# A change to a kernel

A Trainium2 kernel in raw Bass. Each change is traced through the code before it is run; then its result is given, and at the end why.

## The inputs

From the reference program:

~~~python
kernel_name = 'mk_seq_preln_d2_jaxref_r4_ba83b3'
~~~

The reference program's inputs, by name, type and shape:

~~~text
L0_attn_x: float32 [8, 512, 256]
L0_attn_Wq: float32 [256, 256]
L0_attn_Aq: float32 [256, 8]
L0_attn_Bq: float32 [8, 256]
L0_attn_Wk: float32 [256, 256]
L0_attn_Ak: float32 [256, 8]
L0_attn_Bk: float32 [8, 256]
L0_attn_Wv: float32 [256, 256]
L0_attn_Av: float32 [256, 8]
L0_attn_Bv: float32 [8, 256]
L0_attn_Wp: float32 [256, 256]
L0_ffn_gate_w: float32 [8, 256]
L0_ffn_gate_bank: float32 [8, 256, 512]
L0_ffn_up_bank: float32 [8, 256, 512]
L0_ffn_down_bank: float32 [8, 512, 256]
L1_attn_W_in: float32 [3072, 256]
L1_attn_b_in: float32 [3072]
L1_attn_W_out: float32 [256, 1024]
L1_attn_b_out: float32 [256]
L1_ffn_w_gate: float32 [704, 256]
L1_ffn_w_up: float32 [704, 256]
L1_ffn_w_down: float32 [256, 704]
~~~

## The kernel

This version passes the check below. Parts that the changes do not touch are left out, as marked.

~~~python
from contextlib import ExitStack
import math
import numpy as np
import concourse.bass as bass
from concourse import mybir
from concourse.alu_op_type import AluOpType as ALU
ACT = mybir.ActivationFunctionType
AX = mybir.AxisListType
F32, F16, BF16 = mybir.dt.float32, mybir.dt.float16, mybir.dt.bfloat16
I32, U32 = mybir.dt.int32, mybir.dt.uint32
P = 128
B, T, D = 8, 512, 256
N_TOK = B * T
N_TILES = N_TOK // P
QT = T // P
C = D // P
HEADS = 16
GROUP_TILES = ((0, 1), (2,), (3,))
GROUP_COLS = [sum((i + 1) * P for i in g) for g in GROUP_TILES]
GROUPS = len(GROUP_TILES) * HEADS
# ... lines 21 to 27 left out
W1_SCALE = 64.0
V_SCALE = 16.0
E, H0 = 8, 512
W_SCALE = 16.0
SLOTS = N_TOK // P + E - 1
RAW_RING = 2
L1_PARTS = (SLOTS - 7) // 2
GU_LEN, DN_LEN = 2 * D // P * H0, H0 // P * D
H1 = 704
# ... lines 37 to 44 stand in the diff
    def add(self, k=1):
        self.n += k
    def enter(self, trip):
        self.trip, self.mark = trip, self.n
    def leave(self, trips):
        assert self.n - self.mark == self.per, (self.n - self.mark, self.per)
        self.n, self.trip = self.mark + self.per * trips, None
    def value(self, back=0):
        v = self.n - back
        return v if self.trip is None else self.trip * self.per + v
def wait(eng, sem, value):
    if isinstance(value, int) and value <= 0:
        return
    eng.wait_ge(sem, value)
# ... lines 59 to 74 left out
def attention0(block, x_sb, stats, consts, w, sem, sb, banks, lags, at):
    LAG_M, LAG_S = lags
    LAG_WA, LAG_WV = 0, 1
    AT_1, AT_V, AT_XT, AT_0, AT_PV, AT_OUT, AT_OT, AT_YT, AT_PROJ = at
    PV_KT = ((0,), (1,), (2, 3))
    DH, HC = DH0, 8
    CHUNKS, QUADS = HEADS // HC, HEADS // 4
# ... lines 82 to 88 left out
    S, ST, MT, W, ob = banks[0:2], banks[2:4], banks[4], banks[5:7], banks[7]
    ident_f, ident_b, mask = consts["ident_f"], consts["ident_b"], consts["mask"]
# ... lines 91 to 93 left out
    stack = sb("stack0", [P, 4, 2 * T], BF16)
    xn = sb("xn0", [P, 2, D], F32)
    xnT = sb("xnT0", [P, 2, C, T], F16)
    probT = sb("probT0", [P, 2, 4, T_AT[3]], F32)
    one = sb("one0", [P, 1], F32)
    neg_max = sb("neg_max0", [P, 2, QT], F32)
    max_parts = sb("max_parts0", [P, 2, QT, TERMS0 + 2], BF16)
    oT = sb("oT0", [P, T], F32)
    y = sb("y0", [P, 2, QT, P], F32)
    yT = sb("yT0", [P, 2, CHUNKS, T], F16)
    rsum = sb("rsum0", [P, QT * 4], F32)
    parts = sb("parts", [P, 2, 16, 3, DH], BF16)
    rest = sb("rest", [P, 2, 16, DH], F32)
    s_scores = sem("scores_ready")
# ... lines 108 to 112 left out
    s_exp = sem("probsT_ready")
    s_pv = sem("quad_pv_ready")
# ... lines 115 to 132 left out
    def work(k, last):
        out = []
        nxt = [] if last else [1]
        h, r = divmod(k, 3)
        if 0 <= k < GROUPS and r == 0:
            out += [("stack", 0, h + 1)] if h + 1 < HEADS else [("stack", 1, 0) for _ in nxt]
        out += [("piece", 0, 1, p) for p, at_ in enumerate(AT_1) if at_ == k]
        out += [("values", 0, j) for j, at_ in enumerate(AT_V) if at_ == k]
        for _ in nxt:
            out += [("xT", 1, j) for j, at_ in enumerate(AT_XT) if at_ == k]
            out += [("piece", 1, 0, p) for p, at_ in enumerate(AT_0) if at_ == k]
        out += [("oT", 0, c) for c in range(QUADS) if k == 12 * c + AT_OT]
        out += [("yT", 0, c) for c, at_ in enumerate(AT_YT) if at_ == k]
        out += [("proj", 0, i) for i, at_ in enumerate(AT_PROJ) if at_ == k]
        return out
    assert AT_PROJ[-1] - GROUPS < AT_YT[0]
    TAIL = AT_PROJ[-1] + 1 + LAG_WV
# ... lines 150 to 160 left out
    def run(eng, prologue, slot, tallies, next_batch=lambda: None):
# ... lines 162 to 175 left out
    def _(pe):
        work_banks = Banks()
        def scores(b, h, g):
            G = b * GROUPS + 3 * h + g
            if g == 0:
                wait(pe, s_stev[h % 2], b * (HEADS // 2) + h // 2 + 1)
            wait(pe, s_max, G - 1)
            off = 0
            for i in GROUP_TILES[g]:
                L = (i + 1) * P
                out = S[(3 * h + g) % 2][:, off:off + L]
                pe.matmul(out, stack[0:K0, h % 4, i * P:(i + 1) * P], stack[0:K0, h % 4, T:T + L], start=True, stop=False)
                last = pe.matmul(out[:, L - P:L], ident_b[:, :], mask[:, :], start=False, stop=True)
                off += L
            last.then_inc(s_scores, 1)
# ... lines 191 to 198 left out
        def scores_by_key(b, h, r):
            G = b * GROUPS + 3 * h + r
            if r == 0:
                wait(pe, s_rows, b * HEADS + h + 1)
            wait(pe, s_exp, G - 1)
            off = 0
# ... lines 205 to 211 left out
        def pv(b, c, part):
            Q = b * QUADS + c
            if part == 0:
                wait(pe, s_oT, Q)
            wait(pe, s_exp, 12 * Q + 10 + part)
            wait(pe, s_v, b * QT + PV_KT[part][-1] + 1)
            for kt in PV_KT[part]:
                for j in range(4):
                    last = pe.matmul(ob[32 * j:32 * j + VW, kt * P:T], v_stage[:, c // 2, kt, 4 * (c % 2) + j, :],
                                     probT[:, c % 2, j, KT_AT[kt]:KT_AT[kt] + KT_COLS[kt]],
                                     start=kt == 0, stop=kt == QT - 1, tile_position=(0, 32 * j))
            if part == 2:
                last.then_inc(s_pv, 1)
        taken = [None, None]
        def fill(cur, off, kind, *a):
# ... lines 227 to 276 left out
            else:
                i, = a
                wait(pe, s_yT, (b + 1) * CHUNKS)
# ... lines 280 to 296 left out
        def slot(cur, off, k, last):
            b = cur + off
            if k < GROUPS:
                scores(b, k // 3, k % 3)
            if 0 <= k - LAG_S < GROUPS:
                scores_by_key(b, (k - LAG_S) // 3, (k - LAG_S) % 3)
            h, r = divmod(k - LAG_M, 3)
            if r == 0 and 0 <= h < HEADS:
                transpose_max(b, h)
            for kind, ahead, *a in work(k, last):
                fill(cur, off + ahead, kind, *a)
            for part, at_ in enumerate(AT_PV):
                c, r = divmod(k - at_, 12)
                if r == 0 and 0 <= c < QUADS:
                    pv(b, c, part)
        run(pe, prologue, slot, [work_banks.t], next_batch)
    @block.scalar
    def _(act):
        work_banks = Banks()
        def exp(b, h, r):
            wait(act, s_scT, b * GROUPS + 3 * h + r + 1)
            if r == 0:
                wait(act, s_pv, b * QUADS + h // 4 - 1)
            act.activation(probT[:, (h // 4) % 2, h % 4, T_AT[r]:T_AT[r + 1]],
                           ST[(3 * h + r) % 2][:, 0:T_AT[r + 1] - T_AT[r]], ACT.Exp).then_inc(s_exp, 1)
        def put_max(b, h):
            wait(act, s_maxT, b * HEADS + h + 1)
            act.activation(stack[TERMS0:TERMS0 + 2, h % 4, 0:T], MT[TERMS0:TERMS0 + 2, :], ACT.Copy).then_inc(s_rows, 1)
        def take_out(b, c):
            Q = b * QUADS + c
            wait(act, s_pv, Q + 1)
            wait(act, s_y, Q)
            act.activation(oT[:, :], ob[:, :], ACT.Copy).then_inc(s_oT, 1)
        def take(kind, b, *a):
            bank, n = work_banks.next(kind)
            if kind == "stack":
                h, = a
                if h % 2 == 0:
                    wait(act, s_st, b * HEADS + h + 1)
                    wait(act, s_scT, 3 * (b * HEADS + h - 3))
                    act.activation(stack[0:K0, h % 4, :], W[bank][:, :].bitcast(BF16)[0:K0, :], ACT.Copy).then_inc(s_stev[0], 1)
            elif kind == "xT":
                j, = a
                wait(act, s_fill, n)
                act.activation(xnT[:, 0, :, j * P:(j + 1) * P],
                               W[bank][:, 0:D].rearrange("p (c n) -> p c n", c=C), ACT.Copy).then_inc(s_xnTh, 1)
            elif kind == "piece":
                half, p = a
                m = b * 8 + half * 4 + p
                wait(act, s_fill, n)
                wait(act, s_piece, m - 1)
                act.activation(parts[:, p % 2, :, 0, :],
                               W[bank][:, 0:256].rearrange("p (h d) -> p h d", d=DH), ACT.Copy,
                               scale=1.0 / W0_SCALE).then_inc(s_ph, 1)
            elif kind == "values":
                j, = a
                wait(act, s_fill, n)
                wait(act, s_pv, b * QUADS)
                act.activation(v_stage[:, :, j, :, 0:DH], W[bank][:, 0:256].rearrange("p (f h d) -> p f h d", f=2, d=DH),
                               ACT.Copy, scale=1.0 / W0_SCALE).then_inc(s_v, 1)
            elif kind == "yT":
                c, = a
                wait(act, s_fill, n)
                act.activation(yT[:, 0, c, :], W[bank][:, :], ACT.Copy).then_inc(s_yTh, 1)
# ... lines 361 to 366 left out
        def slot(cur, off, k, last):
            b = cur + off
            h, r = divmod(k - LAG_M, 3)
            if r == 0 and 0 <= h < HEADS and h % 2:
                put_max(b, h)
            if 0 <= k - LAG_S < GROUPS:
                exp(b, (k - LAG_S) // 3, (k - LAG_S) % 3)
            c, r = divmod(k - AT_OUT, 12)
            if r == 0 and 0 <= c < QUADS:
                take_out(b, c)
            for kind, ahead, *a in work(k - LAG_WA, last):
                take(kind, b + ahead, *a)
        run(act, prologue, slot, [work_banks.t])
    @block.vector
    def _(dve):
        work_banks = Banks()
        def row_max(b, h, g):
            G = b * GROUPS + 3 * h + g
            wait(dve, s_scores, G + 1)
            off = 0
            for i in GROUP_TILES[g]:
                L = (i + 1) * P
                last = dve.tensor_reduce(neg_max[:, h % 2, i:i + 1], S[(3 * h + g) % 2][:, off:off + L], AX.X, ALU.max, negate=True)
                off += L
            last.then_inc(s_max, 1)
        def split_max(b, h):
# ... lines 393 to 396 left out
            dve.tensor_copy(hi_, neg_max[:, h % 2, :]).then_inc(s_maxp, 1)
            wait(dve, s_maxp, 2 * H + 1)
            dve.tensor_tensor(max_parts[:, h % 2, :, TERMS0 + 1], neg_max[:, h % 2, :], hi_, ALU.subtract).then_inc(s_maxp, 1)
        def put_max(b, h):
            wait(dve, s_maxT, b * HEADS + h + 1)
            dve.tensor_copy(stack[TERMS0:TERMS0 + 2, h % 4, 0:T], MT[TERMS0:TERMS0 + 2, :]).then_inc(s_rows, 1)
        def take(kind, b, *a):
# ... lines 404 to 424 left out
            elif kind == "yT":
                c, = a
                wait(dve, s_yTh, b * CHUNKS + c + 1)
                dve.tensor_tensor(yT[:, 1, c, :], W[bank][:, :], yT[:, 0, c, :], ALU.subtract).then_inc(s_yT, 1)
            elif kind == "oT":
# ... lines 430 to 433 left out
                dve.reciprocal(rsum[:, :].rearrange("p (i j) -> p i j", j=4), o[:, :, :, DH]).then_inc(s_rs, 1)
                wait(dve, s_rs, Q + 1)
                wait(dve, s_yT, b * CHUNKS + c // 2 - 1)
                half = (c % 2) * 4 * DH
                dve.tensor_tensor(y[:, (c // 2) % 2, :, half:half + 4 * DH].rearrange("p i (j d) -> p i j d", d=DH),
                                  o[:, :, :, 0:DH],
                                  rsum[:, :].rearrange("p (i j) -> p i j", j=4).unsqueeze(3).to_broadcast([P, QT, 4, DH]),
# ... lines 441 to 457 left out
        def prologue():
            for j in range(QT):
                normalize(0, j)
                take("xT", 0, j)
            for p in range(PIECES):
                take("piece", 0, 0, p)
            take("stack", 0, 0)
        def slot(cur, off, k, last):
            b = cur + off
            if k < GROUPS:
                row_max(b, k // 3, k % 3)
                if k % 3 == 2:
                    split_max(b, k // 3)
            h, r = divmod(k - LAG_M, 3)
            if r == 0 and 0 <= h < HEADS and h % 2 == 0:
                put_max(b, h)
            if k + 1 in AT_XT and not last:
                normalize(b + 1, AT_XT.index(k + 1))
            for kind, ahead, *a in work(k - LAG_WV, last):
                take(kind, b + ahead, *a)
        run(dve, prologue, slot, [work_banks.t])
    @block.gpsimd
    def _(pool):
# ... lines 481 to 493 left out
        def take(b, half, p):
            m = b * 2 * PIECES + half * PIECES + p
            wait(pool, s_taken, m + 1)
            r, q = rest[:, p % 2, :, :], parts[:, p % 2, :, :, :]
            own(first_copy(q[:, :, 1, :], r))
            own(pool.tensor_tensor(q[:, :, 2, :], r, q[:, :, 1, :], ALU.subtract))
            wait(pool, s_st, b * HEADS - HEADS + 8 * half + 8)
            qs = q_stage[:, half, p, :, 0:TERMS0].rearrange("p h (t d) -> p h t d", d=DH)
            ks = k_stage[:, half, p, :, 0:TERMS0].rearrange("p h (t d) -> p h t d", d=DH)
            put = first_copy
            for dst, src, n_parts in ((0, 0, 3), (3, 0, 2), (5, 0, 1)):
                put(qs[:, :, dst:dst + n_parts, :], q[:, 0:8, src:src + n_parts, :])
                put = copy
            for dst, part, times in ((0, 0, 3), (3, 1, 2), (5, 2, 1)):
                fin = copy(ks[:, :, dst:dst + times, :], q[:, 8:16, part:part + 1, :].to_broadcast([P, 8, times, DH]))
            fin.then_inc(s_piece, 1)
        def prologue():
            pool.memset(one[:, :], 1.0).then_inc(s_const, 1)
            pool.wait_ge(s_const, 1)
            for half in range(2):
                vs = v_stage[:, half, :, :, :].rearrange("p t h d -> p (t h) d")
                pool.memset(vs[:, :, DH:DH + 1], 1.0)
                pool.memset(vs[:, :, DH + 1:VW], 0.0)
                for stage, table, row in ((q_stage, w["alibi_q"], 0.0), (k_stage, w["alibi_k"], 1.0)):
                    pool.memset(stage[:, half, :, :, TERMS0:TERMS0 + 2].rearrange("p t h o -> p (t h) o"), row)
                    last = copy(stage[:, half, :, :, TERMS0 + 2:K0], table[:, :, 8 * half:8 * half + 8, :])
            last = pool.memset(max_parts[:, :, :, 0:TERMS0].rearrange("p r t o -> p (r t) o"), 0.0)
            last.then_inc(s_const, 1)
            for p in range(PIECES):
                take(0, 0, p)
        def slot(cur, off, k, last):
            b = cur + off
            for kind, ahead, *a in work(k - LAG_WV, last):
                if kind == "piece":
# ... lines 528 to 541 stand in the diff
    TERMS = ((0, 0), (0, 1), (1, 0))
    v_stage = sb("v_stage1", [P, 2, QT, 8, 130], F16)
# ... lines 544 to 553 stand in the diff
    v_buf = sb("v_buf", [P, 2, 512], F32)
    t_buf = sb("t_buf", [P, 2, T], F32)
    t_sw = sb("t_swapped", [P, 2, T], F32)
    rope = sb("rope", [P, 4, T], F32)
    z_hi = sb("rope_hi", [P, 4, T], F16)
    z_lo = sb("rope_lo", [P, 4, T], F16)
    w_out = sb("w_out_parts1", [P, 2, CHUNKS, D], F16)
    out_raw = yT[:, :, :, :].rearrange("p a c n -> p (a c n)").bitcast(F32)[:, 0:CHUNKS * D].rearrange("p (c n) -> p c n", n=D)
    s_scores = sem("scores_ready")
    s_max = sem("max_ready")
    s_exp = sem("probs_ready")
    s_pt = sem("probsT_ready")
    s_hi = sem("probs_hi_ready")
    s_lo = sem("probs_lo_ready")
    s_pv = sem("pv_ready")
# ... lines 569 to 585 left out
    s_yT = sem("yT_ready")
    s_proj = sem("x_updated")
    s_const = sem("stages_prepared")
    s_xs = sem("xn_step")
    s_raw = sem("out_weights_loaded")
    s_wout = sem("out_weights_split")
    def work(k, last):
        out = []
        nxt = [] if last else [1]
# ... lines 595 to 663 stand in the diff
                    wait(pe, s_v, b * 2 * QT + (h // 8 + 1) * QT)
            wait(pe, s_lo, G + 1)
            off = 0
            for i in GROUP_TILES[g]:
                o = ob[h % 2][:, i * OW:(i + 1) * OW]
                for kt in range(i + 1):
                    hi, lo = p_hi[g][:, h % 2, off:off + P], p_lo[g][:, h % 2, off:off + P]
                    off += P
                    v = v_stage[:, h // 8, kt, h % 8, :]
                    pe.matmul(o, hi, v[:, 0:65], start=kt == 0, stop=False)
                    pe.matmul(o, hi, v[:, 65:130], start=False, stop=False)
                    last = pe.matmul(o, lo, v[:, 0:65], start=False, stop=kt == i)
            last.then_inc(s_pv, 1)
        taken = [None, None]
        def fill(b, kind, *a):
# ... lines 679 to 689 left out
            elif kind == "qk":
# ... lines 691 to 693 left out
                for n, (x, w_, c) in enumerate(terms):
# ... lines 695 to 697 left out
            elif kind == "V":
# ... lines 699 to 701 left out
                for n, (x, w_, c) in enumerate(terms):
# ... lines 703 to 706 left out
            elif kind == "yT":
                c, = a
                wait(pe, s_y, b * HEADS + HC * (c + 1))
                for i in range(QT):
                    last = pe.transpose(out[:, i * P:(i + 1) * P], y[:, c % 2, i, :], ident_f[:, :])
                taken[bank] = (s_yT, b * CHUNKS + c + 1)
            else:
# ... lines 714 to 716 left out
                wait(pe, s_yT, (b + 1) * CHUNKS)
                terms = [(y_, w_, c) for y_, w_ in TERMS for c in range(CHUNKS)]
                for n, (y_, w_, c) in enumerate(terms):
                    last = pe.matmul(out[:, 0:D], yT[:, y_, c, i * P:(i + 1) * P], w_out[:, w_, c, :],
                                     start=n == 0, stop=n == len(terms) - 1)
                taken[bank] = (s_proj, b * QT + i + 1)
            last.then_inc(s_fill, 1)
        def prologue():
            pe.wait_ge(s_const, 1)
            for j in range(QT):
                fill(0, "xT", j)
            for p in range(2):
                for t in range(2):
                    fill(0, "qk", t, p)
# ... lines 731 to 742 stand in the diff
    @block.scalar
# ... lines 744 to 763 stand in the diff
                j, = a
                wait(act, s_fill, n)
                act.activation(xnT[:, b % 2, :, :, j * P:(j + 1) * P].rearrange("p a c n -> p (a c) n"),
                               W[bank][:, :].bitcast(F16)[:, 0:2 * D].rearrange("p (k n) -> p k n", n=P),
                               ACT.Copy).then_inc(s_xnT, 1)
            elif kind == "qk":
                t, p = a
                wait(act, s_fill, n)
                wait(act, s_sw, 16 * 4 * (unit(b, t, p) // 2))
                act.activation(t_buf[:, t, :], W[bank][:, :], ACT.Identity, scale=1.0 / W1_SCALE,
                               bias=w["bias_qk"][:, 0, t * PAIRS + p:t * PAIRS + p + 1]).then_inc(s_t, 1)
            elif kind == "yT":
                c, = a
                wait(act, s_fill, n)
                if b == 0 and c == 0:
                    wait(act, s_wout, 2)
                act.activation(yT[:, 0, c, :], W[bank][:, :], ACT.Copy).then_inc(s_yTh, 1)
        def rope_hi(b, t, p):
            U = unit(b, t, p)
            wait(act, s_z, U + 1)
            wait(act, s_scores, 6 * (U // 2 - 1))
            act.activation(z_hi[:, U % 4, :], rope[:, U % 4, :], ACT.Copy).then_inc(s_zh, 1)
        def value_hi(b, half, j):
            m = (b * 2 + half) * QT + j
            wait(act, s_vt, m + 1)
            wait(act, s_pv, 3 * (b * HEADS - HEADS + 8 * half + 8))
            act.activation(v_stage[:, half, j, :, 0:64], v_buf[:, j % 2, :].rearrange("p (h d) -> p h d", d=64),
                           ACT.Copy).then_inc(s_vh, 1)
        def split_out_weights():
            wait(act, s_raw, 16)
            act.activation(w_out[:, 0, :, :], out_raw, ACT.Copy, scale=W1_SCALE).then_inc(s_wout, 1)
        def prologue():
            for j in range(QT):
                take("xT", 0, j)
            for p in range(2):
                for t in range(2):
                    take("qk", 0, t, p)
                for t in range(2):
                    rope_hi(0, t, p)
            for j in range(QT):
                take("V", 0, 0, j)
# ... lines 805 to 842 stand in the diff
            wait(dve, s_rs, b * HEADS + h + 1)
            wait(dve, s_yT, b * CHUNKS + c - 1)
            dve.tensor_tensor(y[:, c % 2, :, (h % HC) * DH:(h % HC + 1) * DH], o[:, :, 0:64],
                              rsum[:, h % 2, :].unsqueeze(2).to_broadcast([P, QT, DH]),
                              ALU.mult).then_inc(s_y, 1)
        def take(kind, b, *a):
            bank, n = work_banks.next()
            if kind == "qk":
                t, p = a
# ... lines 852 to 854 left out
                dve.scalar_tensor_tensor(out=rope[:, U % 4, :], in0=W[bank][:, :],
                                         scalar=w["bias_qk"][:, 1, t * PAIRS + p:t * PAIRS + p + 1],
                                         in1=w["cos"][:, t, :], op0=ALU.add, op1=ALU.mult).then_inc(s_u, 1)
            elif kind == "V":
# ... lines 859 to 862 left out
                dve.scalar_tensor_tensor(out=v_buf[:, j % 2, :], in0=W[bank][:, :], scalar=V_SCALE / W1_SCALE,
                                         in1=w["bias"][:, half * 512:half * 512 + 512],
                                         op0=ALU.mult, op1=ALU.add).then_inc(s_vt, 1)
            elif kind == "yT":
                c, = a
                wait(dve, s_yTh, b * CHUNKS + c + 1)
                dve.tensor_tensor(yT[:, 1, c, :], W[bank][:, :], yT[:, 0, c, :], ALU.subtract).then_inc(s_yT, 1)
# ... lines 870 to 893 left out
                                     op0=ALU.mult, op1=ALU.subtract).then_inc(s_wout, 1)
        def prologue():
            for j in range(QT):
                normalize(0, j)
                take("xT", 0, j)
            for p in range(2):
                for t in range(2):
                    take("qk", 0, t, p)
            for j in range(QT):
# ... lines 903 to 917 stand in the diff
    @block.gpsimd
    def _(pool):
        def rotate(b, t, p):
            U = unit(b, t, p)
            wait(pool, s_sw, 16 * 4 * (U // 2 + 1))
            pool.tensor_tensor(t_sw[:, t, :], t_sw[:, t, :], w["sin"][:, t, :], ALU.mult).then_inc(s_w, 1)
            wait(pool, s_u, U + 1)
            wait(pool, s_w, U + 1)
            pool.tensor_tensor(rope[:, U % 4, :], rope[:, U % 4, :], t_sw[:, t, :], ALU.add).then_inc(s_z, 1)
# ... lines 927 to 947 left out
        def slot(b, k, last):
            for ahead, half, j in of("V", k - LAG_VL, last):
                value_lo(b + ahead, half, j)
            for t in range(2):
                for ahead, t_, p in of("qk", k - LAG_ZL[t], last):
                    if t_ == t:
                        rope_lo(b + ahead, t, p)
                for ahead, t_, p in of("qk", k - LAG_W[t], last):
                    if t_ == t:
                        rotate(b + ahead, t, p)
        run(pool, prologue, slot, besides=aside[2])
    @block.sync
    def _(sp):
        sp.dma_start(out_raw, d["w_out1"].rearrange("(c p) n -> p c n", p=P)).then_inc(s_raw, 16)
        for pr in range(B * PAIRS):
            wait(sp, s_t, 2 * pr + 2)
            wait(sp, s_z, 2 * pr)
# ... lines 965 to 967 left out
class L1Weights:
    def __init__(self, nc, scope, sem, w_raw):
        self.sb = lambda name, shape, dt: scope.enter_context(nc.sbuf_tensor(name + "_sb", shape, dt, side="right"))
        self.w_raw = w_raw[:, :, :].rearrange("p r n -> p (r n)").rearrange("p (c n) -> p c n", c=C)
        self.bias = self.sb("bias1", [P, HEADS * DH1], F32)
        self.bias_qk = self.sb("bias_qk1", [P, 2, HEADS], F32)
        self.bias_out = self.sb("bias_out1", [P, D], F32)
        self.cos = self.sb("cos", [P, 2, T], F32)
        self.sin = self.sb("sin", [P, 2, T], F32)
# ... lines 977 to 980 left out
    def load_columns(self, sp, d, i, of):
        n = 3 * HEADS * DH1 // of
        cols = bass.ds(i * n, n)
        sp.dma_start(self.w_raw[:, :, cols], d["w_in1"].rearrange("(c p) n -> p c n", p=P)[:, :, cols]).then_inc(self.s_raw, 16)
        m = HEADS * DH1 // of
        sp.dma_start(self.bias[:, bass.ds(i * m, m)],
# ... lines 987 to 998 left out
def l1_attention(nc, d, x_sb, stats, consts, pos, ys, l1, raw_scope, sem, psb, scope):
    banks = [scope.enter_context(nc.psum_tensor(f"a1_bank{i}", [P, 512], F32)) for i in range(8)]
    w_in = l1.sb("w_in1", [P, 2, C, 3 * HEADS * DH1], F16)
    w_raw, bias = l1.w_raw, l1.bias
    bn, mv, sd, rstd = (stats[k] for k in ("bn", "mv", "sd", "rstd"))
    s_scaled = sem("l1_value_bias_scaled")
    s_hi = sem("l1_weights_high_ready")
# ... lines 1006 to 1033 left out
    with nc.Block() as block:
        @block.vector
        def _(dve):
            partial_stats(dve, 0)
            variances(dve, GROUP_A)
            for c in range(C):
                dve.wait_ge(s_hi, c + 1)
# ... lines 1041 to 1047 left out
        def _(pool):
# ... lines 1049 to 1051 left out
            pool.tensor_scalar(bias[:, :], bias[:, :], V_SCALE, 1.0, ALU.mult, ALU.mult).then_inc(s_scaled, 1)
# ... lines 1053 to 1055 left out
        def _(act):
            act.wait_ge(l1.s_raw, 16 * L1_PARTS)
            for c in range(C):
                act.activation(w_in[:, 0, c, :], w_raw[:, c, :], ACT.Copy, scale=W1_SCALE).then_inc(s_hi, 1)
# ... lines 1060 to 1095 left out
def moe(nc, d, x_sb, stats, consts, pos, xs, raw, l1_scope, sem, tensors, s_ln):
    ys = nc.dram_tensor("sorted_results", (SLOTS * P, D), F32).ap()
    ident_f, ident_h = consts["ident_f"], consts["ident_h"]
    with ExitStack() as scope:
        sb = tensors(scope)
# ... lines 1101 to 1103 left out
        banks = [scope.enter_context(nc.psum_tensor(f"moe_bank{i}", [P, 512], F32)) for i in range(8)]
        with ExitStack() as inner:
            moe_route(nc, d, x_sb, stats, ident_f, sem, tensors(inner), s_ln, xs, raw, w_gu, w_dn, pos, tile_expert, banks)
# ... lines 1107 to 1110 left out
def moe_route(nc, d, x_sb, stats, ident_f, sem, sb, s_ln, xs, raw, w_gu, w_dn, pos, tile_expert, banks):
# ... lines 1112 to 1121 left out
    rows = sb("rows", [P, N_TILES, 2 * D], F16)
# ... lines 1123 to 1133 left out
    s_hi = sem("row_high_ready")
# ... lines 1135 to 1154 left out
    after = range(ALONG, E * W_PIECES)
    with nc.Block() as block:
# ... lines 1157 to 1167 left out
        def _(dve):
# ... lines 1169 to 1174 left out
            for t in range(N_TILES + 1):
# ... lines 1176 to 1181 left out
                if t >= 1:
                    dve.wait_ge(s_hi, t)
# ... lines 1184 to 1266 left out
        def _(act):
            def weights_high(k):
# ... lines 1269 to 1271 left out
                raw_, hi = cut(e, q, 0)
                act.activation(hi, raw_, ACT.Copy, scale=W_SCALE).then_inc(s_whi, 1)
            for t in range(N_TILES):
                act.wait_ge(s_h, t + 1)
                act.activation(rows[:, t, 0:D], h[:, t % H_RING, :], ACT.Copy).then_inc(s_hi, 1)
# ... lines 1277 to 1279 left out
                act.activation(hT[:, t % 2, :, :], banks[t % 2][:, 0:D].rearrange("p (c n) -> p c n", c=C),
                               ACT.Copy).then_inc(s_hT, 1)
# ... lines 1282 to 1286 left out
        def _(pool):
            pool.wait_ge(s_pos, 1)
            for t in range(N_TILES):
                pool.wait_ge(s_rows, t + 1)
                pool.indirect_dma_start(xs[:, :], bass.IndirectOffsetOnAxis(ap=pos[:, t:t + 1], axis=0),
                                        rows[:, t, :], None).then_inc(s_scat, 16)
            pool.wait_ge(s_scat, 16 * N_TILES)
def moe_experts(nc, d, l1, ident_h, sem, sb, xs, ys, w_gu, w_dn, tile_expert, banks):
    HC = H0 // P
# ... lines 1296 to 1316 left out
    HEAD, TAIL = 6, SLOTS - 1
# ... lines 1318 to 1328 left out
    with nc.Block() as block:
# ... lines 1330 to 1353 left out
        def _(pe):
# ... lines 1355 to 1364 left out
            def step(s, r, half):
# ... lines 1366 to 1387 left out
                if on(t):
# ... lines 1389 to 1391 left out
                    products(((Y[r], 0, D),), HC, hidT[:, r, :, :, :], w_dn, e).then_inc(s_y, 1)
            run(pe, step)
        @block.scalar
        def _(act):
            def step(s, r, half):
                t = s - 1
                if on(t):
                    wait(act, s_hid, t + 1)
                    wait(act, s_ht, t - 1)
                    act.activation(hid_part[:, 1 - r, 0, :], hid[:, 1 - r, :], ACT.Copy).then_inc(s_hh, 1)
                t = s - 3
                if on(t):
                    wait(act, s_y, t + 1)
                    wait(act, s_out[1 - r], 16 * (half + (r - 3) // 2))
                    act.activation(y[:, 1 - r, :], Y[1 - r][:, 0:D], ACT.Copy, scale=1.0 / W_SCALE).then_inc(s_yc, 1)
# ... lines 1407 to 1411 left out
                if on(t):
                    wait(act, s_xt, t + 1)
                    wait(act, s_gu, t - 1)
                    act.activation(xT[:, 1 - r, :, :, :].rearrange("p a c n -> p (a c n)"),
                                   XT[:, :].bitcast(F16)[:, 0:2 * D], ACT.Copy).then_inc(s_xT, 1)
# ... lines 1417 to 1440 left out
def per_block(a, rows=P):
# ... lines 1442 to 1453 left out
def fp4_ffn(nc, d, x_sb, stats, consts, sem, tensors, s_ln, out_view):
    ident_f, ident_h = consts["ident_f"], consts["ident_h"]
    RT = -(-H1 // P)
    LAST = H1 - (RT - 1) * P
    PIECES = [(a, min(a + 256, H1)) for a in range(0, H1, 256)]
    NP = len(PIECES)
    with ExitStack() as scope:
        sb = tensors(scope)
# ... lines 1462 to 1464 left out
        gu_bank = [scope.enter_context(nc.psum_tensor(f"gu_bank{j}", [P, 512], F32)) for j in range(NP)]
        xt_bank = scope.enter_context(nc.psum_tensor("xt_bank", [P, 512], F32))
        ht_bank = scope.enter_context(nc.psum_tensor("ht_bank", [P, 1024], F32))
        y_bank = [scope.enter_context(nc.psum_tensor(f"y_bank{j}", [P, 512], F32)) for j in range(2)]
        with ExitStack() as inner, nc.Block() as block:
# ... lines 1470 to 1490 left out
            bank_of = [xt_bank, y_bank[0], y_bank[1]] + gu_bank
# ... lines 1492 to 1537 left out
            def _(pe):
                for u, (m, i, k) in enumerate(units):
# ... lines 1540 to 1543 left out
                    if u >= len(bank_of):
                        pe.wait_ge(s_wT, u - len(bank_of) + 1)
                    bank = bank_of[u % len(bank_of)]
                    if k is None:
                        rows = P if i < RT - 1 else LAST
# ... lines 1549 to 1553 left out
                    else:
                        cols = P if k < RT - 1 else LAST
# ... lines 1556 to 1558 left out
            def _(act):
                def high(m):
                    act.wait_ge(s_q, ("gate", "up", "down").index(m) + 1)
                    act.activation(part[m][:, 0, :], raw[m][:, :], ACT.Copy).then_inc(s_wh, 1)
                high("gate")
                for u, (m, i, k) in enumerate(units):
# ... lines 1565 to 1568 left out
                    if k is None:
                        rows = P if i < RT - 1 else LAST
                        n0, n1 = next((a, b) for a, b in PIECES if a <= i * P < b)
                        col = 2 * n0 + (n1 - n0) * (m == "up") + i * P - n0
                        act.activation(w_gu[:, :, :, col:col + rows].rearrange("p a c n -> p (a c) n"),
                                       bank[:, :].bitcast(F16)[:, 0:2 * C * rows].rearrange("p (k n) -> p k n", k=2 * C),
                                       ACT.Copy).then_inc(s_wT, 1)
                    else:
                        cols = P if k < RT - 1 else LAST
                        act.activation(w_dn[0:cols, k, i * P:(i + 1) * P], bank[0:cols, 0:P], ACT.Copy).then_inc(s_wT, 1)
# ... lines 1579 to 1587 left out
        sb = tensors(scope)
        V = H1 + D
        NB = V // FP4_BLOCK
        AHEAD = 4
# ... lines 1592 to 1620 left out
        HEAD, TAIL = 4, N_TILES - AHEAD
# ... lines 1622 to 1636 left out
        with nc.Block() as block:
            @block.tensor
            def _(pe):
                PASSES = ((0, 0), (0, 1), (1, 0))
                def step(s, r):
# ... lines 1642 to 1665 left out
                    if on(t):
                        wait(pe, s_hqT, t + 1)
                        wait(pe, s_res, t - 1)
                        for k in range(RT):
                            rows = P if k < RT - 1 else LAST
# ... lines 1671 to 1675 left out
            def _(act):
                def step(s, r):
                    t = s + 1
                    if on(t):
                        wait(act, s_xt, t + 1)
                        wait(act, s_gu, t * NP - NP)
                        act.activation(xqT[:, 1 - r, 0, :, :].rearrange("p c n -> p (c n)"), xt_bank[:, 0:D],
                                       ACT.Copy).then_inc(s_xh, 1)
                    t = s - 3
                    if on(t):
                        wait(act, s_ht, t + 1)
                        wait(act, s_y, t - 1)
                        act.activation(hqT[:, 1 - r, :], ht_bank[:, 0:RT * P], ACT.Copy).then_inc(s_hqT, 1)
# ... lines 1689 to 1695 left out
                    if on(u) or on(u + AHEAD):
                        lo, hi = columns(u)
                        wait(act, s_quot, u + AHEAD + 1)
                        act.activation(magic[:, 1 - r, lo:hi], quot[:, 1 - r, lo:hi], ACT.Abs, scale=GRID_SHIFT).then_inc(s_magic, 1)
                    t = s + AHEAD
                    if on(t):
                        wait(act, s_quot, t - 1)
                        act.activation(pair[:, r, H1:V], token(x_sb, t), ACT.Identity,
                                       bias=neg_mean[:, bass.ds(t, 1)], scale=stats["rstd"][:, bass.ds(t, 1)]).then_inc(s_xn, 1)
                run(act, step)
            @block.vector
            def _(dve):
                def step(s, r):
# ... lines 1709 to 1732 left out
                    lo, hi = columns(u)
# ... lines 1734 to 1741 left out
                    dve.tensor_reduce(sc, blocks_of(src), AX.X, ALU.max, apply_absolute_value=True).then_inc(s_max, 1)
# ... lines 1743 to 1762 left out
            def _(pool):
                def step(s, r):
# ... lines 1765 to 1768 left out
                    lo, hi = columns(u)
# ... lines 1770 to 1782 left out
def build(nc, d, out):
    with ExitStack() as ctx:
# ... lines 1785 to 1788 left out
        sb = tensors(ctx)
# ... lines 1790 to 1808 left out
        with ExitStack() as scope:
            psb = tensors(scope)
            banks = [scope.enter_context(nc.psum_tensor(f"a0_bank{i}", [P, 512], F32)) for i in range(8)]
# ... lines 1812 to 1821 left out
            with nc.Block() as block:
# ... lines 1823 to 1857 left out
                def _(dve):
                    for m in range(3):
                        for c in range(C):
                            dve.wait_ge(s_lora, 2 * m + c + 1)
                            cols = w_raw[:, c, :].rearrange("p (f m n) -> p f m n", f=2, m=3)[:, :, m, :]
                            dve.scalar_tensor_tensor(
                                out=cols, in0=banks[2 * m + c][:, 0:D].rearrange("p (f n) -> p f n", f=2), scalar=2.0,
                                in1=cols, op0=ALU.mult, op1=ALU.add).then_inc(s_fold, 1)
# ... lines 1866 to 1874 left out
                def _(act):
                    act.wait_ge(s_w, 160)
                    act.activation(w_out[:, 0, :, :], w_out_raw[:, :, :], ACT.Copy, scale=W0_SCALE).then_inc(s_high, 1)
                    act.wait_ge(s_fold, 8)
                    act.activation(w_in[:, 0, :, :], w_raw[:, :, :], ACT.Copy, scale=W0_SCALE).then_inc(s_high, 1)
# ... lines 1880 to 1901 left out
def host_constants():
    bf = mybir.dt.np(BF16)
    def three(v):
        v = v.astype(np.float32)
        hi = v.astype(bf)
# ... lines 1907 to 1928 left out
    rows = lambda m, s: np.tile((m * np.float32(s)).T, (P // DH1, 1))
# ... lines 1930 to 1956 left out
~~~

## The check

Each version is built for the chip and then run in the instruction-level simulator with its race detector on. The run must end, and the outputs must be finite and agree with the reference within bounds. A version can fail by a data race, a semaphore race, a deadlock, NaN or inf, wrong values, a read of memory that it has not written, or a refusal by the build. The simulator fills memory that was never written with NaN and refuses most reads of bytes that still belong to an earlier tile.

## Change 1, to the kernel above

~~~diff
--- before.py
+++ after.py
@@ -37,8 +37,8 @@
 FP4_BLOCK = 16
 LAGS0 = (4, 6)
 AT0 = ((1, 4, 7, 10), (13, 16, 19, 22), (24, 27, 30, 33), (31, 34, 37, 40), (17, 20, 23), 24, 26, (63, 66), (73, 76, 91, 94))
-AT1 = (tuple(6 * p - 11 for p in range(HEADS // 2)), tuple(6 * p - 9 for p in range(HEADS // 2)),
-       (5, 11, 14, 17), (29, 32, 35, 41), (20, 23, 26, 28), (55, 56, 57, 58), 1)
+AT1 = (tuple(3 * p - 6 for p in range(HEADS // 2)), tuple(3 * p - 5 for p in range(HEADS // 2)),
+       (1, 7, 8, 9), (16, 18, 19, 21), (10, 12, 13, 15), (27, 28, 29, 29), 0)
 class Tally:
     def __init__(self, per):
         self.per, self.n, self.trip = per, 0, None
@@ -528,14 +528,15 @@
                     take(b + ahead, *a)
         run(pool, prologue, slot, [chain])
 def attention1(block, x_sb, stats, consts, w, d, sem, sb, banks, aside):
-    LAG_T, LAG_HI, LAG_LO, LAG_PV = 2, 2, 3, 4
-    LAG_WA, LAG_WV, LAG_VH, LAG_VL = 0, 1, 3, 4
-    LAG_W, LAG_ZH, LAG_ZL = (5, 4), (6, 5), (7, 6)
+    LAG_T, LAG_HI, LAG_LO, LAG_PV = 1, 1, 1, 2
+    LAG_WA, LAG_WV, LAG_VH, LAG_VL = 1, 1, 1, 2
+    LAG_W, LAG_ZH, LAG_ZL = (3, 2), (4, 3), (4, 3)
     LAG_OUT = LAG_PV + 3
     AT_Q, AT_K, AT_V1, AT_V0, AT_XT, AT_PROJ, YT_LAG = AT1
     DH, HC = DH1, P // DH1
     CHUNKS = HEADS // HC
     PAIRS = HEADS // 2
+    SLOTS_ = 3 * PAIRS
     OW = 65
     S, PT, W, ob = banks[0:2], banks[2:4], banks[5:7], (banks[4], banks[7])
     ident_f, ident_b, ident_h, mask = consts["ident_f"], consts["ident_b"], consts["ident_h"], consts["mask"]
@@ -544,10 +545,10 @@
     xn = sb("xn1", [P, 2, D], F32)
     xn_part = sb("xn_part", [P, 2, 2, D], F16)
     xnT = sb("xnT1", [P, 2, 2, C, T], F16)
-    prob = [sb(f"prob1_{g}", [P, n], F32) for g, n in enumerate(GROUP_COLS)]
+    prob = sb("prob1", [P, 2, 2, T], F32)
     p_hi = [sb(f"p_hi1_{g}", [P, 2, n], F16) for g, n in enumerate(GROUP_COLS)]
     p_lo = [sb(f"p_lo1_{g}", [P, 2, n], F16) for g, n in enumerate(GROUP_COLS)]
-    neg_max = sb("neg_max1", [P, QT], F32)
+    neg_max = sb("neg_max1", [P, 2, QT], F32)
     y = sb("y1", [P, 2, QT, P], F32)
     yT = sb("yT1", [P, 2, CHUNKS, T], F16)
     rsum = sb("rsum1", [P, 2, QT], F32)
@@ -595,69 +596,75 @@
         for t, slots in ((0, AT_Q), (1, AT_K)):
             out += [("qk", 0, t, p) for p, at in enumerate(slots) if at == k >= 0]
             for _ in nxt:
-                out += [("qk", 1, t, p) for p, at in enumerate(slots) if at < 0 and at + GROUPS == k]
+                out += [("qk", 1, t, p) for p, at in enumerate(slots) if at < 0 and at + SLOTS_ == k]
         out += [("V", 0, 1, j) for j, at in enumerate(AT_V1) if at == k]
         for _ in nxt:
             out += [("xT", 1, j) for j, at in enumerate(AT_XT) if at == k]
             out += [("V", 1, 0, j) for j, at in enumerate(AT_V0) if at == k]
-        out += [("yT", 0, c) for c in range(CHUNKS) if k == 3 * (HC * (c + 1) - 1) + LAG_OUT + YT_LAG]
         out += [("proj", 0, i) for i, at in enumerate(AT_PROJ) if at == k]
+        out += [("yT", 0, c) for c in range(CHUNKS) if k == 3 * c + LAG_OUT + (c == 0)]
         return out
     def of(kind, k, last):
         return [(ahead, *a) for kind_, ahead, *a in work(k, last) if kind_ == kind]
     TAIL = AT_PROJ[-1] + 1 + LAG_WV
-    assert AT_PROJ[-1] - GROUPS < 3 * (HC - 1) + LAG_OUT + YT_LAG
+    assert AT_PROJ[-1] - SLOTS_ <= LAG_OUT
     class Banks:
         def __init__(self):
             self.n = 0
         def next(self):
             self.n += 1
             return self.n % 2, self.n
-    def bank_of(h, g):
-        return (3 * h + g) % 2
+    def count(b, h, g):
+        return b * GROUPS + 2 * (3 * (h // 2) + g) + h % 2
+    def prob_of(h, g, cols):
+        return prob[:, h % 2, (h // 2 + g) % 2, cols]
     def unit(b, t, p):
         return (b * PAIRS + p) * 2 + t
     def run(eng, prologue, slot, besides=None):
         prologue()
         for b in range(B):
             last = b == B - 1
-            for k in range(GROUPS):
+            for k in range(SLOTS_):
                 if b == 0 and besides:
-                    besides(eng, k)
+                    besides(eng, 2 * k)
+                    besides(eng, 2 * k + 1)
                 slot(b, k, last)
-                if b > 0 and k + GROUPS < TAIL:
-                    slot(b - 1, k + GROUPS, False)
-        for k in range(GROUPS, TAIL):
+                if b > 0 and k + SLOTS_ < TAIL:
+                    slot(b - 1, k + SLOTS_, False)
+        for k in range(SLOTS_, TAIL):
             slot(B - 1, k, True)
     @block.tensor
     def _(pe):
         work_banks = Banks()
-        def scores(b, h, g):
-            G = b * GROUPS + 3 * h + g
-            pr = b * PAIRS + h // 2
-            if g == 0 and h % 2 == 0:
+        def scores(b, p, g):
+            G = count(b, 2 * p, g)
+            pr = b * PAIRS + p
+            at_q, at_k = 2 * (pr % 2), 2 * (pr % 2) + 1
+            if g == 0:
                 wait(pe, s_zl, 2 * pr + 2)
-            wait(pe, s_exp, G - 1)
+            wait(pe, s_exp, G)
             off = 0
             for i in GROUP_TILES[g]:
                 L = (i + 1) * P
-                out = S[bank_of(h, g)][:, off:off + L]
-                rows, at_q, at_k = slice((h % 2) * DH, (h % 2 + 1) * DH), 2 * (pr % 2), 2 * (pr % 2) + 1
                 for n, (q, k) in enumerate(((z_hi, z_hi), (z_hi, z_lo), (z_lo, z_hi))):
-                    pe.matmul(out, q[rows, at_q, i * P:(i + 1) * P], k[rows, at_k, 0:L], start=n == 0, stop=False)
-                last = pe.matmul(out[:, L - P:L], ident_b[:, :], mask[:, :], start=False, stop=True)
+                    for a in range(2):
+                        rows = slice(a * DH, (a + 1) * DH)
+                        pe.matmul(S[a][:, off:off + L], q[rows, at_q, i * P:(i + 1) * P], k[rows, at_k, 0:L], start=n == 0, stop=False)
+                for a in range(2):
+                    last = pe.matmul(S[a][:, off + L - P:off + L], ident_b[:, :], mask[:, :], start=False, stop=True)
+                    if i == GROUP_TILES[g][-1]:
+                        last.then_inc(s_scores, 1)
                 off += L
-            last.then_inc(s_scores, 1)
         def transpose_probs(b, h, g):
-            G = b * GROUPS + 3 * h + g
+            G = count(b, h, g)
             wait(pe, s_exp, G + 1)
             wait(pe, s_lo, G - 1)
             for n in range(GROUP_COLS[g] // P):
-                last = pe.transpose(PT[bank_of(h, g)][:, n * P:(n + 1) * P],
-                                    prob[g][:, n * P:(n + 1) * P], ident_f[:, :])
+                last = pe.transpose(PT[h % 2][:, n * P:(n + 1) * P],
+                                    prob_of(h, g, slice(n * P, (n + 1) * P)), ident_f[:, :])
             last.then_inc(s_pt, 1)
         def pv(b, h, g):
-            G = b * GROUPS + 3 * h + g
+            G = count(b, h, g)
             if g == 0:
                 wait(pe, s_y, b * HEADS + h - 1)
                 if h % 8 == 0:
@@ -731,12 +738,14 @@
             for j in range(QT):
                 fill(0, "V", 0, j)
         def slot(b, k, last):
-            if k < GROUPS:
+            if k < SLOTS_:
                 scores(b, k // 3, k % 3)
-            if 0 <= k - LAG_T < GROUPS:
-                transpose_probs(b, (k - LAG_T) // 3, (k - LAG_T) % 3)
-            if 0 <= k - LAG_PV < GROUPS:
-                pv(b, (k - LAG_PV) // 3, (k - LAG_PV) % 3)
+            for a in range(2):
+                if 0 <= k - LAG_T < SLOTS_:
+                    transpose_probs(b, (k - LAG_T) // 3 * 2 + a, (k - LAG_T) % 3)
+            for a in range(2):
+                if 0 <= k - LAG_PV < SLOTS_:
+                    pv(b, (k - LAG_PV) // 3 * 2 + a, (k - LAG_PV) % 3)
             for kind, ahead, *a in work(k, last):
                 fill(b + ahead, kind, *a)
         run(pe, prologue, slot)
@@ -744,20 +753,21 @@
     def _(act):
         work_banks = Banks()
         def exp(b, h, g):
-            G = b * GROUPS + 3 * h + g
+            G = count(b, h, g)
             wait(act, s_max, G + 1)
-            wait(act, s_pt, G - 2)
+            wait(act, s_pt, G - 3)
             off = 0
             for i in GROUP_TILES[g]:
                 L = (i + 1) * P
-                last = act.activation(prob[g][:, off:off + L], S[bank_of(h, g)][:, off:off + L], ACT.Exp, bias=neg_max[:, i:i + 1])
+                last = act.activation(prob_of(h, g, slice(off, off + L)), S[h % 2][:, off:off + L], ACT.Exp,
+                                      bias=neg_max[:, h % 2, i:i + 1])
                 off += L
             last.then_inc(s_exp, 1)
         def hi(b, h, g):
-            G = b * GROUPS + 3 * h + g
+            G = count(b, h, g)
             wait(act, s_pt, G + 1)
             wait(act, s_pv, G - 5)
-            act.activation(p_hi[g][:, h % 2, :], PT[bank_of(h, g)][:, 0:GROUP_COLS[g]], ACT.Copy).then_inc(s_hi, 1)
+            act.activation(p_hi[g][:, h % 2, :], PT[h % 2][:, 0:GROUP_COLS[g]], ACT.Copy).then_inc(s_hi, 1)
         def take(kind, b, *a):
             bank, n = work_banks.next()
             if kind == "xT":
@@ -805,38 +815,39 @@
                 value_hi(0, 0, j)
             split_out_weights()
         def slot(b, k, last):
+            for kind, ahead, *a in work(k - LAG_WA, last):
+                take(kind, b + ahead, *a)
+            for a in range(2):
+                if 0 <= k - LAG_HI < SLOTS_:
+                    hi(b, (k - LAG_HI) // 3 * 2 + a, (k - LAG_HI) % 3)
+                if k < SLOTS_:
+                    exp(b, k // 3 * 2 + a, k % 3)
             for ahead, half, j in of("V", k - LAG_VH, last):
                 value_hi(b + ahead, half, j)
             for t in range(2):
                 for ahead, t_, p in of("qk", k - LAG_ZH[t], last):
                     if t_ == t:
                         rope_hi(b + ahead, t, p)
-            if 0 <= k - LAG_HI < GROUPS:
-                hi(b, (k - LAG_HI) // 3, (k - LAG_HI) % 3)
-            for kind, ahead, *a in work(k - LAG_WA, last):
-                take(kind, b + ahead, *a)
-            if k < GROUPS:
-                exp(b, k // 3, k % 3)
         run(act, prologue, slot, besides=aside[0])
     @block.vector
     def _(dve):
         work_banks = Banks()
         def row_max(b, h, g):
-            G = b * GROUPS + 3 * h + g
+            G = count(b, h, g)
             wait(dve, s_scores, G + 1)
             off = 0
             for i in GROUP_TILES[g]:
                 L = (i + 1) * P
-                last = dve.tensor_reduce(neg_max[:, i:i + 1], S[bank_of(h, g)][:, off:off + L], AX.X, ALU.max, negate=True)
+                last = dve.tensor_reduce(neg_max[:, h % 2, i:i + 1], S[h % 2][:, off:off + L], AX.X, ALU.max, negate=True)
                 off += L
             last.then_inc(s_max, 1)
         def lo(b, h, g):
-            G = b * GROUPS + 3 * h + g
+            G = count(b, h, g)
             wait(dve, s_hi, G + 1)
-            dve.tensor_tensor(p_lo[g][:, h % 2, :], PT[bank_of(h, g)][:, 0:GROUP_COLS[g]], p_hi[g][:, h % 2, :],
+            dve.tensor_tensor(p_lo[g][:, h % 2, :], PT[h % 2][:, 0:GROUP_COLS[g]], p_hi[g][:, h % 2, :],
                               ALU.subtract).then_inc(s_lo, 1)
         def take_out(b, h):
-            wait(dve, s_pv, b * GROUPS + 3 * (h + 1))
+            wait(dve, s_pv, count(b, h, 2) + 1)
             c = h // HC
             o = ob[h % 2][:, 0:QT * OW].rearrange("p (i n) -> p i n", n=OW)
             dve.reciprocal(rsum[:, h % 2, :], o[:, :, 64]).then_inc(s_rs, 1)
@@ -903,15 +914,18 @@
                 take("V", 0, 0, j)
             split_out_weights()
         def slot(b, k, last):
-            h, r = divmod(k - LAG_OUT, 3)
-            if r == 0 and 0 <= h < HEADS:
-                take_out(b, h)
-            if 0 <= k - LAG_LO < GROUPS:
-                lo(b, (k - LAG_LO) // 3, (k - LAG_LO) % 3)
+            p, r = divmod(k - LAG_OUT, 3)
+            if r == 0 and 0 <= p < PAIRS:
+                for a in range(2):
+                    take_out(b, 2 * p + a)
+            for a in range(2):
+                if k < SLOTS_:
+                    row_max(b, k // 3 * 2 + a, k % 3)
+            for a in range(2):
+                if 0 <= k - LAG_LO < SLOTS_:
+                    lo(b, (k - LAG_LO) // 3 * 2 + a, (k - LAG_LO) % 3)
             for kind, ahead, *a in work(k - LAG_WV, last):
                 take(kind, b + ahead, *a)
-            if k < GROUPS:
-                row_max(b, k // 3, k % 3)
             if k + 1 in AT_XT and not last:
                 normalize(b + 1, AT_XT.index(k + 1))
         run(dve, prologue, slot, besides=aside[1])
~~~

### Trace

1. Hunks in order.
- AT1: new slot tables, on a scale of 24 slots instead of 48.
- Lags: LAG_T=LAG_HI=LAG_LO=1, LAG_PV=2, so LAG_OUT=5. LAG_WA goes from 0 to 1 and SLOTS_=24.
- Buffers: `prob` becomes one [P,2,2,512] F32 tile and `neg_max` becomes [P,2,QT].
- `work`: wraps at SLOTS_, and yT moves to `3*c + LAG_OUT + (c == 0)`, after proj.
- `count`, `prob_of` and `run`: pair-interleaved numbering, with `besides` called twice per slot.
- PE: `scores` does two heads at once into S[0] and S[1]; transposes use PT[h%2]; pv uses ob[h%2].
- ACT: exp and hi are renumbered, and takes move to the front of the slot.
- DVE: order becomes take_out, row_max, lo, takes.

2. Numbering. `count = 48b + 2(3(h//2)+g) + h%2`, which is 48b+2k+a for slot k. PE, ACT and DVE all emit a=0 then a=1 per slot, so s_scores, s_max, s_exp, s_pt, s_hi, s_lo and s_pv advance in that order. k=0 gives 0,1 and k=23 gives 46,47; batch 1 starts at 48. No gap.

3. S banks. `wait(pe, s_exp, G)` with G=48b+2k means both exps of slot k-1 are done, hence their row_max too. In g=0 (tiles 0,1) the increment is only under `i == GROUP_TILES[g][-1]`, so S[0] has no later write once row_max(a=0) may read it. PE may still write S[1], another bank. Do different row tiles write one bank? Rows 0:64 go only to S[0] and rows 64:128 only to S[1]. `start=n==0` for i=1 clears bits after i=0 in that bank has ended; the data stay. Both groups come out whole.

4. neg_max. Does row_max of slot k overwrite a value that exp of k-1 still reads? Different halves per a, and s_scores for k was raised after PE waited for s_exp ≥ 2k. Ordered through PE.

5. prob. The index (h//2+g)%2 equals k%2 because 3p+g and p+g share parity; 24 is even, so batches keep it. The last user is G-4, and `wait(act, s_pt, G - 3)` is its completion. Column counts 384, 384, 512 fit T=512.

6. PT, p_hi and p_lo. PT[h%2] was last used by G-2; `wait(pe, s_lo, G - 1)` covers lo(G-2), which itself followed hi(G-2). p_hi[g][h%2] was last read by pv G-6; `wait(act, s_pv, G - 5)` matches, and lo inherits it via s_hi. The old constants remain right under the new count.

7. ob. Head h-2 used ob[h%2]; `wait(pe, s_y, b*HEADS+h-1)` is its take_out. For p=1: pv(k=3) is PE slot 5; take_out(0,1) is DVE slot 5, first in the slot, needing s_pv ≥ count(0,h,2)+1 = 5 and 6, from pv(k=2) in PE slot 4. No cycle. h=8 starts at k=12, PE slot 14, and finds V half 1 (last V at 9, DVE 10, ACT 10, pool 11). Head 9 follows head 8.

8. Unchanged pair counts. rope_hi waits `6*(U//2-1)`: six score increments per pair, equal to the new count at the end of pair pr-2. value_hi half 0 waits 48b-24 (heads 0–7 of b-1, four pairs × 6) and half 1 waits 48b. V1 j=0 at work 1 makes ACT slot 2 wait for pv(b-1,23), which is PE slot (b-1,25), run right after (b,1). Met.

9. Work banks: can a fill wait on a take that lies behind a later score? Fill n needs take n-2. DVE takes of slot k come after row_max(k+1), so three fills in one combined slot would hang if the first is freed by such a take. Fills per slot, with the tail of b-1 added:
- 0: Q. 1: K,V. 2: yT7. 3: Q,proj. 4: K,proj. 5: proj,proj.
- 6: Q,yT0. 7: K,V. 8: V,yT. 9: Q,V. 10: K,xT. 11: yT.
- 12: Q,xT. 13: K,xT. 14: yT. 15: Q,xT. 16: K,V. 17: yT.
- 18: Q,V. 19: K,V. 20: yT. 21: Q,V. 22: K. 23: yT.
The maximum is two. The tight place is slot 5: proj3 needs proj1, taken in DVE slot (b-1,29), which needs only PE work up to pv of slot 5. Slot 6: Q needs proj2, taken in DVE slot (b-1,30) after row_max(6) and lo(5); PE issues scores(6) and transposes(5) before that fill. Passable.

10. Does take order equal fill order? PE: work_b(k), work_{b-1}(k+24). ACT and DVE, lag 1: work_b(k-1), work_{b-1}(k+23). Across the seam both give (b-1,23), (b,0), (b-1,24). TAIL=29+1+1=31; the last proj take is slot 30, pair 7 take_out 26, yT7 27, rope_lo of the last qk 25. Nothing is cut off.

11. y and yT. DVE waits its own s_yT in take_out: chunk c needs 8b+c-1. yT(c-2) is taken at 3c (or 3c+1), take_out(c) at 3c+5, so it is earlier in the queue. For c=1 of b+1, yT7 of b is taken at slot 3 against 8. yT overwrite: the last proj fill of b-1 is slot 5, yT0 fills at slot 6 on the same PE queue, and ACT waits s_fill. The `(c == 0)` extra provides that. proj0 at 27 waits for s_yT, raised in DVE slot 27, which needs no later PE work.

12. Rope chain. Q(p) is at 3p-6 and K(p) at 3p-5; ACT takes at 3p-5 and 3p-4, the DMA follows, pool rotates at 3p-3, ACT rope_hi and pool rope_lo at 3p-2, scores at 3p. t_buf reuse needs DMA p-1, whose inputs came at 3p-7 and whose `s_z` wait is rotate(p-2), pool slot 3p-9. For p=0,1 of the next batch, works are 18,19,21,22, with lo at 22 and 25 (that is, slot 1), before scores at 24 and 27. U order holds. v_buf reuse: V1 j=3 is taken at 10, after value_lo j=1 at pool 9. The waits inside the omitted qk, V, rope_lo and value_lo lines are not visible; their counts concern units this change leaves alone.

13. xT. normalize runs at DVE slots 9, 11, 12, 14 before fills 10, 12, 13, 15. xnT of batch b+1 overwrites b-1's half; those reads precede on PE. ACT takes xT3 at 16, V0 j=0 only needs tile 0, and Q of b+1 starts at 18. The chain closes in time.

14. `besides` gets 2k and 2k+1, up to 47: the same 48 calls in the same order on each engine. Their contents are omitted.

15. Space. prob grows from 5120 to 8192 bytes and neg_max by 16. The total cannot be formed from the printed lines. Operands stay legal: ScalarE bias is a [P,1] SBUF slice, and GpSimd gains no PSUM access.

16. Weighing. No data race, count error or cycle appears. The riskiest new access is the work bank reuse at slots 5–6 with two proj fills in one slot; the empty work(5) and DVE's tail slot 29 close it. For yT reuse, `c == 0` closes it. Remaining doubt lies in omitted waits and 3 KiB of SBUF. The forecast is that the version passes.

Verdict before the run: it passes the check (chance of passing: 85 in 100).

### Result

The version passed the check. It also gave the right result on a Trainium2 chip.

## Why change 1 passed

A near version deadlocked:

~~~text
DeadlockException: Deadlock detected!
simulate(): machine quiescent with 12 timeline(s) still parked — deadlock:
  Core 0: PE waits for DVE, DVE waits for PE.
  The program has branches, so an instruction said to be still to come may never run.
  Core 0: PE is stuck at I-16930 (EventSemaphore, just before kernel.py:727): rope_cos_ready_a1 (Sem179) is 22 and must be >= 23. DVE I-31141 (TensorScalarPtr, kernel.py:866) would add 1, but comes 5 instructions after I-31132, where DVE is stuck; 105 more instructions would add to it.
[cut]
~~~

From that version to this one:

~~~diff
--- before.py
+++ after.py
@@ -39,5 +39,5 @@
 AT0 = ((1, 4, 7, 10), (13, 16, 19, 22), (24, 27, 30, 33), (31, 34, 37, 40), (17, 20, 23), 24, 26, (63, 66), (73, 76, 91, 94))
 AT1 = (tuple(3 * p - 6 for p in range(HEADS // 2)), tuple(3 * p - 5 for p in range(HEADS // 2)),
-       (1, 6, 7, 9), (16, 18, 19, 21), (10, 12, 13, 15), (27, 27, 28, 29), 0)
+       (1, 7, 8, 9), (16, 18, 19, 21), (10, 12, 13, 15), (27, 28, 29, 29), 0)
 class Tally:
     def __init__(self, per):
@@ -603,10 +603,10 @@
             out += [("V", 1, 0, j) for j, at in enumerate(AT_V0) if at == k]
         out += [("proj", 0, i) for i, at in enumerate(AT_PROJ) if at == k]
-        out += [("yT", 0, c) for c in range(CHUNKS) if k == 3 * c + LAG_OUT + YT_LAG]
+        out += [("yT", 0, c) for c in range(CHUNKS) if k == 3 * c + LAG_OUT + (c == 0)]
         return out
     def of(kind, k, last):
         return [(ahead, *a) for kind_, ahead, *a in work(k, last) if kind_ == kind]
     TAIL = AT_PROJ[-1] + 1 + LAG_WV
-    assert AT_PROJ[-1] - SLOTS_ <= LAG_OUT + YT_LAG
+    assert AT_PROJ[-1] - SLOTS_ <= LAG_OUT
     class Banks:
         def __init__(self):
~~~

The easiest break is the pair of work banks. `Banks.next` alternates two banks, and `taken[bank]` records the take each fill depends on. DVE takes the work of slot k in slot k+1, after that slot's `row_max`, which needs scores PE issues in slot k+1. With those takes on DVE, a third fill in one combined slot can wait on something behind PE itself.

The near version had this. `(27, 27, 28, 29)` wraps to slots 3, 3, 4, 5, so slot 3 holds Q, proj, proj. The message fits. `rope_cos_ready_a1` must reach 23: 16 units of batch 0, four for pairs 0 and 1 of batch 1, Q and K of pair 2, then Q of pair 3, filled in slot 3. DVE stands 5 instructions before that take, likely at `row_max` of slot 4.

`(27, 28, 29, 29)` gives slot 3 Q, proj; slot 4 K, proj; slot 5 proj, proj. Slot 5 has room because `3 * c + LAG_OUT + (c == 0)` moves yT0 to slot 6, and V leaves 6 for 7. No slot has three fills. The yT move also puts the last reads of old `yT` before yT0's fill. The near version filled yT0 just before proj at 29, a likely race that its run, stopped at slot 3 of batch 1, did not reach. The rule comes from the code's queue order and two banks; the message confirms it.

The trace in hindsight. The forecast was right. Step 9 decided it: its table recounts to at most two fills per combined slot, and it names three as the hang, which is the near version's fault. Step 11 rightly gives `(c == 0)` its role for `yT` reuse. Step 3 is false in "Rows 0:64 go only to S[0] and rows 64:128 only to S[1]": the mask matmul with `ident_b[:, :]` uses all 128 rows and writes both banks; only the q·k matmuls are split so. Steps 12, 14 and 15 rested on left-out waits, `besides` bodies and an unprinted space total; the result settles that these pass the check and that the build finds space.

To carry over. When a software pipeline's slots are compressed and its work table repacked, count the fills per combined slot, wrapped tail of the previous batch included, against the rotating banks, and check whether the take that frees a bank sits behind work the filling engine has not yet issued.
